# Pacing of the 128 routing-table scatters on the GpSimd queue at the start of the attention-and-experts phase

A Trainium2 kernel in raw Bass, reviewed for correctness before it was run.

## The reference

~~~python
import numpy as np
import jax
import jax.numpy as jnp
def _softmax(x, axis=-1):
    return jax.nn.softmax(x, axis=axis)
def _gelu(x):
    return jax.nn.gelu(x, approximate=True)
def _silu(x):
    return jax.nn.silu(x)
def _sigmoid(x):
    return jax.nn.sigmoid(x)
def _layernorm(x, axis=-1, eps=1e-05):
    m = jnp.mean(x, axis=axis, keepdims=True)
    v = jnp.var(x, axis=axis, keepdims=True)
    return (x - m) / jnp.sqrt(v + eps)
def _scatter_add(tgt, idx, src, axis=0):
    return tgt.at[idx].add(src)
def _segment_sum(src, seg, n):
    return jax.ops.segment_sum(src, seg, n)
kernel_name = 'mk_prb_d1_jaxref_r8_8197c9'
def setup_inputs(seed: int=0):
    np.random.seed(seed)
    _w = jnp.asarray
    def _L0_attn_setup():
        import jax, jax.numpy as jnp
        import numpy as np
        D_MODEL = 256
        H = 16
        D_K = D_MODEL // H
        key = jax.random.key(seed)
        ks = jax.random.split(key, 9)
        b, n, d = (2, 256, D_MODEL)
        s = 1.0 / np.sqrt(d)
        return {'x': jax.random.normal(ks[0], (b, n, d), jnp.float32), 'Wq': jax.random.normal(ks[1], (d, d), jnp.float32) * s, 'bq': jax.random.normal(ks[2], (d,), jnp.float32) * 0.01, 'Wk': jax.random.normal(ks[3], (d, d), jnp.float32) * s, 'bk': jax.random.normal(ks[4], (d,), jnp.float32) * 0.01, 'Wv': jax.random.normal(ks[5], (d, d), jnp.float32) * s, 'bv': jax.random.normal(ks[6], (d,), jnp.float32) * 0.01, 'Wo': jax.random.normal(ks[7], (d, d), jnp.float32) * s, 'bo': jax.random.normal(ks[8], (d,), jnp.float32) * 0.01}
    _L0_attn_in = _L0_attn_setup()
    def _L0_ffn_setup():
        import jax, jax.numpy as jnp
        import numpy as np
        H = 256
        E = 16
        K = 4
        I = 176
        IS = 176 * 2
        B, S = (1, 128)
        key = jax.random.key(seed)
        ks = jax.random.split(key, 9)
        scale = 0.02
        return {'hidden_states': jax.random.normal(ks[0], (B, S, H), dtype=jnp.float32), 'gate_w': jax.random.normal(ks[1], (E, H), dtype=jnp.float32) * scale, 'w_gate': jax.random.normal(ks[2], (E, H, I), dtype=jnp.float32) * scale, 'w_up': jax.random.normal(ks[3], (E, H, I), dtype=jnp.float32) * scale, 'w_down': jax.random.normal(ks[4], (E, I, H), dtype=jnp.float32) * scale, 'sw_gate': jax.random.normal(ks[5], (H, IS), dtype=jnp.float32) * scale, 'sw_up': jax.random.normal(ks[6], (H, IS), dtype=jnp.float32) * scale, 'sw_down': jax.random.normal(ks[7], (IS, H), dtype=jnp.float32) * scale}
    _L0_ffn_in = _L0_ffn_setup()
    _d = {'L0_attn_x': _L0_attn_in['x'], 'L0_attn_Wq': _L0_attn_in['Wq'], 'L0_attn_bq': _L0_attn_in['bq'], 'L0_attn_Wk': _L0_attn_in['Wk'], 'L0_attn_bk': _L0_attn_in['bk'], 'L0_attn_Wv': _L0_attn_in['Wv'], 'L0_attn_bv': _L0_attn_in['bv'], 'L0_attn_Wo': _L0_attn_in['Wo'], 'L0_attn_bo': _L0_attn_in['bo'], 'L0_ffn_gate_w': _L0_ffn_in['gate_w'], 'L0_ffn_w_gate': _L0_ffn_in['w_gate'], 'L0_ffn_w_up': _L0_ffn_in['w_up'], 'L0_ffn_w_down': _L0_ffn_in['w_down'], 'L0_ffn_sw_gate': _L0_ffn_in['sw_gate'], 'L0_ffn_sw_up': _L0_ffn_in['sw_up'], 'L0_ffn_sw_down': _L0_ffn_in['sw_down']}
    _x0 = _d['L0_attn_x']
    _d['L0_attn_x'] = jax.random.normal(jax.random.fold_in(jax.random.key(seed), 1), (4, 1024, 256), dtype=_x0.dtype)
    del _x0
    return _d
def reference(L0_attn_x, L0_attn_Wq, L0_attn_bq, L0_attn_Wk, L0_attn_bk, L0_attn_Wv, L0_attn_bv, L0_attn_Wo, L0_attn_bo, L0_ffn_gate_w, L0_ffn_w_gate, L0_ffn_w_up, L0_ffn_w_down, L0_ffn_sw_gate, L0_ffn_sw_up, L0_ffn_sw_down):
    def _L0_attn_ref(x, Wq, bq, Wk, bk, Wv, bv, Wo, bo):
        import jax, jax.numpy as jnp
        import numpy as np
        D_MODEL = 256
        H = 16
        D_K = D_MODEL // H
        b, n, d = x.shape
        h, dk = (H, D_K)
        def split_heads(t):
            return t.reshape(b, n, h, dk).transpose(0, 2, 1, 3)
        q = split_heads(x @ Wq + bq)
        k = split_heads(x @ Wk + bk)
        v = split_heads(x @ Wv + bv)
        scores = jnp.einsum('bhqd,bhkd->bhqk', q, k) / jnp.sqrt(jnp.float32(dk))
        causal = jnp.tril(jnp.ones((n, n), dtype=bool))
        scores = jnp.where(causal[None, None], scores, -jnp.inf)
        attn = jax.nn.softmax(scores, axis=-1)
        out = jnp.einsum('bhqk,bhkd->bhqd', attn, v)
        out = out.transpose(0, 2, 1, 3).reshape(b, n, d)
        return out @ Wo + bo
    def _L0_ffn_ref(hidden_states, gate_w, w_gate, w_up, w_down, sw_gate, sw_up, sw_down):
        import jax, jax.numpy as jnp
        import numpy as np
        H = 256
        E = 16
        K = 4
        I = 176
        IS = 176 * 2
        B, S = (1, 128)
        orig_shape = hidden_states.shape
        x = hidden_states.reshape(-1, H)
        T = x.shape[0]
        logits = jnp.einsum('th,eh->te', x, gate_w)
        scores = jax.nn.softmax(logits, axis=-1)
        topk_w, topk_idx = jax.lax.top_k(scores, K)
        topk_w = topk_w / jnp.sum(topk_w, axis=-1, keepdims=True)
        combine = jnp.zeros((T, E), dtype=x.dtype)
        combine = combine.at[jnp.arange(T)[:, None], topk_idx].add(topk_w)
        g = jnp.einsum('th,ehi->tei', x, w_gate)
        u = jnp.einsum('th,ehi->tei', x, w_up)
        a = jax.nn.silu(g) * u
        a = a * combine[:, :, None]
        y = jnp.einsum('tei,eih->th', a, w_down)
        sg = x @ sw_gate
        su = x @ sw_up
        y = y + jax.nn.silu(sg) * su @ sw_down
        return y.reshape(orig_shape)
    x = L0_attn_x
    xn = _layernorm(x, axis=-1)
    x = x + _L0_attn_ref(xn, L0_attn_Wq, L0_attn_bq, L0_attn_Wk, L0_attn_bk, L0_attn_Wv, L0_attn_bv, L0_attn_Wo, L0_attn_bo) + _L0_ffn_ref(xn, L0_ffn_gate_w, L0_ffn_w_gate, L0_ffn_w_up, L0_ffn_w_down, L0_ffn_sw_gate, L0_ffn_sw_up, L0_ffn_sw_down)
    return x
_drawn_inputs = setup_inputs
def setup_inputs(seed=0):
    import zlib
    import numpy as np
    out = dict(_drawn_inputs(seed))
    spreads = {}
    factors = {'L0_attn_bq': 64.0,
     'L0_attn_bk': 64.0,
     'L0_attn_bv': 36.409,
     'L0_attn_bo': 39.848,
     'L0_ffn_gate_w': 8.0,
     'L0_ffn_w_gate': 8.0,
     'L0_ffn_w_up': 8.0,
     'L0_ffn_w_down': 7.998,
     'L0_ffn_sw_gate': 2.907,
     'L0_ffn_sw_up': 2.878,
     'L0_ffn_sw_down': 2.875,
     'L0_attn_Wq': 3.5,
     'L0_attn_Wk': 3.512,
     'L0_attn_Wv': 2.761}
    for name, (base, spread) in spreads.items():
        noise = np.random.default_rng([zlib.crc32(name.encode()), seed]).standard_normal(out[name].shape)
        drawn = base * np.exp(spread * noise) if base else spread * noise
        out[name] = jnp.asarray(drawn.astype(out[name].dtype))
    for name, factor in factors.items():
        out[name] = (out[name] * factor).astype(out[name].dtype)
    return out
~~~

## The kernel before

This version passed the check below.

Parts that the change does not touch are left out, as marked.

~~~python
from contextlib import ExitStack
import concourse.bass as bass
from concourse import mybir
F32 = mybir.dt.float32
F16 = mybir.dt.float16
BF16 = mybir.dt.bfloat16
I32 = mybir.dt.int32
U32 = mybir.dt.uint32
ALU = mybir.AluOpType
ACT = mybir.ActivationFunctionType
AX = mybir.AxisListType
P = 128
XS = 64.0
WS = 256.0
HS = 8.0
PASSES = [(0, 0), (0, 1), (1, 0)]
QS = 4.0
ONES = 1024.0
HALVES = 2
TERMS = 3
NB = 3
MASKED = -1e30
LN_EPS = 1e-5
def token_mixer_with_experts(nc, x, wq, bq, wk, bk, wv, bv, wo, bo,
                             gate_w, w_gate, w_up, w_down, sw_gate, sw_up, sw_down, out):
    B, N, D = x.shape
    T = B * N
    E, _, I = w_gate.shape
    SH = sw_gate.shape[1] // I
    EW = E + SH
    H, DK = 16, D // 16
    TOPK = 4
    HC = D // P
    IP = I // 2
    TT = T // P
    CH = 512
    NCH = T // CH
    TPC = CH // P
    HG = H // 4
    NG = B * HG
    KT = N // P
    QC = N // CH
    UT = T * TOPK // P + E
    RS = UT * P
    STK = TERMS * DK
    STM = STK + 2
    VW = 4 * (DK + 1)
# ... lines 48 to 50 left out
    xrow_d = nc.dram_tensor("xrow_d", (T + P, 2 * D), F16).ap()
    xcol_d = nc.dram_tensor("xcol_d", (TT, P, 4 * P), F16).ap()
    q_d = nc.dram_tensor("q_d", (B, HALVES, HG, 2, DK, 2, N), F16).ap()
    k_d = nc.dram_tensor("k_d", (B, HALVES, HG, 2, DK, 2, N), F16).ap()
    v_d = nc.dram_tensor("v_d", (B, HG, P, KT * VW), F32).ap()
    slot_d = nc.dram_tensor("slot_d", (RS, 2), I32).ap()
    acc_d = nc.dram_tensor("acc_d", (T + P, D), F32).ap()
    rsum_d = nc.dram_tensor("rsum_d", (2, 4, N), F32).ap()
    keep = ExitStack()
    with keep:
        def alloc(ctx):
            def sb(name, shape, dt=F32):
                return ctx.enter_context(nc.sbuf_tensor(name, shape, dt))
            def ps(name, shape, dt=F32):
                return ctx.enter_context(nc.psum_tensor(name, shape, dt))
            def sem(name):
                return ctx.enter_context(nc.semaphore(name))
# ... lines 68 to 112 left out
QK_LOADS = 12
# ... lines 114 to 116 left out
def prepare(nc, s):
    D, E, HC, H, DK, TT, TPC, CH, NCH = s.D, s.E, s.HC, s.H, s.DK, s.TT, s.TPC, s.CH, s.NCH
    I, IP, HG, SH = s.I, s.IP, s.HG, s.SH
    MO = D // P
    EPC = E // NCH
    assert EPC == SH == 2 and NCH % 2 == 0 and NCH >= 6 and s.QC == 2 and s.HG == 2 * MO
    with ExitStack() as ctx:
# ... lines 124 to 133 left out
        X = sb("X", [P, 2, TPC, D])
        XN = sb("XN", [P, TPC, D])
        XR = sb("XR", [P, 2, TPC, 2, D], F16)
        XT = sb("XT", [P, 2, TPC, 2, HC, P], F16)
# ... lines 138 to 144 left out
        F = sb("F", [P, 2, CH])
        F2 = sb("F2", [P, 4, HALVES, CH], F16)
        V = sb("V", [P, HG * TPC * 4, DK + 1])
# ... lines 148 to 503 left out
def route(nc, s):
    TT, E, TOPK, UT, RS = s.TT, s.E, s.TOPK, s.UT, s.RS
    with ExitStack() as ctx:
# ... lines 507 to 539 left out
        UC = (UT + P - 1) // P
# ... lines 541 to 591 left out
                last = pe.matmul(te_p[:, c], te16[:, c:c + 1], s.ident16[:, :], start=True, stop=True)
            last.then_inc(mm, 1)
        @block.vector
        def _(dve):
            done = [0]
            def then(ins):
                done[0] += 1
                ins.then_inc(step, 1)
                dve.wait_ge(step, done[0])
            then(dve.tensor_reduce(mx[:, :], s.logits[:, :, :], AX.X, ALU.max))
            then(dve.tensor_tensor(sh[:, :, :], s.logits[:, :, :], per_token(mx), ALU.subtract))
            dve.wait_ge(expd, 1)
            dve.wait_ge(const, 1)
            then(dve.tensor_reduce(sm[:, :], ex[:, :, :], AX.X, ALU.add))
            then(dve.reciprocal(rs[:, :], sm[:, :]))
            then(dve.tensor_tensor(sc[:, :, :], ex[:, :, :], per_token(rs), ALU.mult))
            for t in range(TT):
                last = dve.max(top8[:, t], sc[:, t])
            then(last)
            for t in range(TT):
                last = dve.max_index(idx8[:, t], top8[:, t], sc[:, t])
            then(last)
            then(dve.tensor_copy(idxf[:, :, :], idx8[:, :, 0:TOPK]))
            then(dve.tensor_reduce(tsum[:, :], top8[:, :, 0:TOPK], AX.X, ALU.add))
            then(dve.reciprocal(trec[:, :], tsum[:, :]))
            then(dve.scalar_tensor_tensor(out=s.entry[:, :, :].bitcast(F32)[:, :, 1].rearrange("p (t k) -> p t k", k=TOPK),
                                          in0=top8[:, :, 0:TOPK], scalar=1.0 / (HS * WS),
                                          in1=trec[:, :].rearrange("p (t a) -> p t a", a=1)
                                          .broadcast_to([P, TT, TOPK]), op0=ALU.mult, op1=ALU.mult))
            then(dve.tensor_tensor(hot[:, :, :, :], idxf[:, :, :].rearrange("p t (k a) -> p k t a", a=1)
                                   .broadcast_to([P, TOPK, TT, E]),
                                   iota_e[:, :].rearrange("p (a b e) -> p a b e", a=1, b=1)
                                   .broadcast_to([P, TOPK, TT, E]), ALU.is_equal))
            then(dve.tensor_tensor(m2[:, :, :, :], hot[:, 0:2], hot[:, 2:4], ALU.add))
            dve.tensor_tensor(chosen[:, :, :], m2[:, 0], m2[:, 1], ALU.add).then_inc(mm, 1)
            dve.wait_ge(mm, 3)
            for e in range(E):
                last = dve.tensor_tensor_scan(csum[:, e], cnt_p[:, :, e], zero[:, :], 0.0, ALU.add, ALU.add)
            then(last)
            then(dve.tensor_tensor(exc[:, :, :], csum[:, :, :], cnt_p[:, :, :].rearrange("p t e -> p e t"), ALU.subtract))
            then(dve.tensor_scalar(total_i[:, :], csum[:, :, TT - 1], float(P - 1), None, ALU.add))
            then(dve.tensor_scalar(tiles_i[:, :], total_i[:, :], 7, None, ALU.arith_shift_right))
            then(dve.tensor_copy(tiles_f[:, :], tiles_i[:, :]))
            then(dve.tensor_tensor_scan(tend[:, :], tiles_f[:, :], zero[:, 0:E], 0.0, ALU.add, ALU.add))
            then(dve.tensor_tensor(cmp[:, :, :],
                                   iota_u[:, :].rearrange("p (u a) -> p u a", a=1).broadcast_to([P, UC, E - 1]),
                                   tend[:, 0:E - 1].rearrange("p (a e) -> p a e", a=1).broadcast_to([P, UC, E - 1]),
                                   ALU.is_ge))
            then(dve.tensor_reduce(te[:, :], cmp[:, :, :], AX.X, ALU.add))
            dve.tensor_copy(te16[:, :], te[:, :]).then_inc(mm, 1)
            then(dve.tensor_tensor(base[:, :], tend[:, :], tiles_f[:, :], ALU.subtract))
            then(dve.tensor_scalar(base[:, :], base[:, :], float(P), None, ALU.mult))
            then(dve.tensor_tensor(place[:, :, :], rank_p[:, :, :], exc[:, :, :].rearrange("p e t -> p t e"), ALU.add))
            then(dve.tensor_tensor(place[:, :, :], place[:, :, :],
                                   base[:, :].rearrange("p (a e) -> p a e", a=1).broadcast_to([P, TT, E]), ALU.add))
            then(dve.tensor_tensor(pk[:, :, :, :], place[:, :, :].rearrange("p (a t) e -> p a t e", a=1)
                                   .broadcast_to([P, TOPK, TT, E]), hot[:, :, :, :], ALU.mult))
            then(dve.tensor_reduce(posf[:, :, :].rearrange("p t k -> p k t"), pk[:, :, :, :], AX.X, ALU.add))
            pf = posf[:, :, :].rearrange("p t k -> p (t k)")
            then(dve.tensor_copy(pos_i[:, :], pf))
            then(dve.tensor_scalar(hi_i[:, :], pos_i[:, :], 7, None, ALU.arith_shift_right))
            then(dve.tensor_copy(hi_f[:, :], hi_i[:, :]))
            then(dve.tensor_scalar(pt_f[:, :], pf, float(UT), None, ALU.mult))
            then(dve.scalar_tensor_tensor(out=slot_f[:, :], in0=hi_f[:, :], scalar=1.0 - P * UT, in1=pt_f[:, :],
                                          op0=ALU.mult, op1=ALU.add))
            then(dve.tensor_copy(s.slot_i[:, :], slot_f[:, :]))
            dve.wait_ge(mm, 5)
            dve.tensor_copy(s.tile_e[:, :], te_p[:, :, :].rearrange("p c t -> p (c t)")[:, 0:UT]).then_inc(routed, 1)
def attention_and_experts(nc, s):
    D, N, B, H, DK, HG, NG, KT, QC, CH, TT = s.D, s.N, s.B, s.H, s.DK, s.HG, s.NG, s.KT, s.QC, s.CH, s.TT
    STK, STM, VW = s.STK, s.STM, s.VW
    E, SH, I, IP, HC, UT, TOPK, T = s.E, s.SH, s.I, s.IP, s.HC, s.UT, s.TOPK, s.T
    Qs, Ks, Vs, qk_in, v_in = s.Qs, s.Ks, s.Vs, s.qk_in, s.v_in
    assert N == 2 * CH and HG == 4 and QC == 2
    with ExitStack() as ctx:
        sb, ps, sem = s.alloc(ctx)
        PB = 3
        probs = sb("probs", [P, PB, 4 * CH])
        part = sb("part", [P, 2, 2, 2, 2, KT])
        rmax = sb("rmax", [P, 2, 4 * KT])
        nm = sb("nm", [4 * KT, 2, 2, P], F16)
        oe = sb("oe", [P, QC, CH])
        sums = sb("sums", [P, 4 * N // P])
        recs = sb("recs", [P, 4 * N // P])
        rb = sb("rb", [P, QC, CH])
        OT = sb("OT", [P, HG, N])
        YA = sb("YA", [P, KT, D])
        slots = sb("slots", [P, UT, 2], I32)
        GB, AHEAD = 8, 10
        XG = sb("XG", [P, GB, 2, HC, P], F16)
        XC = sb("XC", [P, 2, 2, HC, P], F16)
        xs = sb("xs", [P, 2, D])
        th = sb("th", [P, I])
        sg = sb("sg", [P, I])
        FB = 3
        hf = sb("hf", [P, FB, I])
        h16 = sb("h16", [IP, 2, 2, 2, P], F16)
        YB = 4
        Y = sb("Y", [P, YB, D])
        smp = ps("smp", [P, 2, CH])
        stp = ps("stp", [P, 2, CH])
        pvp = ps("pvp", [P, CH])
        gup = ps("gup", [P, CH])
        turn = ps("turn", [P, CH])
        outs = ps("outs", [P, 2, D])
        mxp = smp[0:4 * KT, 0, 0:P]
        xp = turn[:, 0:2 * P].bitcast(F16)
        hp = turn[0:IP, 2 * P:4 * P]
        yp = outs[:, 0]
        wop = outs[:, 1]
        last_tiles = [smp[:, 0, 0:D], smp[:, 1, 0:D], stp[:, 0, 0:D], stp[:, 1, 0:D], gup[:, 0:D], turn[:, 0:D], yp,
                      pvp[:, 0:D]]
        SLOTS = 20
        SU = TT * SH
        NV = SU + UT
        TURN, FINISH, RECIPS, OUT0 = 18, 6, 3, 6
        PROJECT_FROM = 8
        def max_pieces():
            out = []
            for j in range(2):
                out += [(j, ((0, 0, P, 0), (2, 0, 3 * P, P))),
                        (j, ((1, 0, 2 * P, 0), (5, CH, 2 * P, 2 * P))),
                        (j, ((3, 0, CH, 0),)), (j, ((4, 0, CH, 0),)), (j, ((5, 0, CH, 0),)),
                        (j, ((6, 0, CH, 0),)), (j, ((7, 0, CH, 0),)), (j, ((7, CH, CH, 0),)),
                        (j, ((4, CH, P, 0), (6, CH, 3 * P, P)))]
            return out
        MAXP = max_pieces()
        MP = len(MAXP)
        STEPS = [(q, t, max(0, t * P - q * CH)) for q in range(QC) for t in range((q + 1) * CH // P)]
        NST = len(STEPS)
        DIAG = [st for st, (q, t, _) in enumerate(STEPS) if t * P >= q * CH]
        SCP = []
        for st, (_, _, q0) in enumerate(STEPS):
            SCP += [(st, (0, 1))] if CH - q0 <= CH // 2 else [(st, (0,)), (st, (1,))]
        assert len(SCP) == SLOTS and MP == TURN
        LAST = [max(n for n, x in enumerate(SCP) if x[0] == st) for st in range(NST)]
        def values_at(n):
            return [st for st in range(NST) if LAST[st] + 1 == n]
        def project_at(g, n):
            k = g % HG * SLOTS + n - PROJECT_FROM
            return k // 2 if g >= HG and k >= 0 and k % 2 == 0 and k // 2 < KT else None
        def fixed_work(g, n):
            st, pairs = SCP[n]
            w = CH - STEPS[st][2]
            work = 100 + len(pairs) * (w * 5 // 12 )
            work += 330 if n < TURN and g + 1 < NG else 0
            work += sum(200 + w * 7 // 6 for w in (CH - STEPS[x][2] for x in values_at(n)))
            return work + (1750 if project_at(g, n) is not None else 0)
        def spread_units():
            halves = []
            for v in range(NV + LAG):
                halves += [(0, v)] * (v < NV) + [(1, v - LAG)] * (v >= LAG)
            cost = [(880 if v < SU else 1200, 980)[h] for h, v in halves]
            every = [(g, n) for g in range(NG) for n in range(SLOTS)]
            per_slot = (sum(cost) + sum(fixed_work(g, n) for g, n in every)) / (len(every) - SPARE)
            first, second, i, used = {}, {}, 0, 0
            for k, x in enumerate(every):
                used += fixed_work(*x)
                for _ in range(2):
                    if i < len(halves) and used + cost[i] / 2 <= per_slot * (k + 1) and x not in (first, second)[halves[i][0]]:
                        (first, second)[halves[i][0]][x] = halves[i][1]
                        used += cost[i]
                        i += 1
            assert i == len(halves)
            return first, second
        LAG, SPARE = 2, 4
        FIRST, SECOND = spread_units()
        second_slot = {v: g * SLOTS + n for (g, n), v in SECOND.items()}
        def half_after(b, h):
            last = (b + 1) * HG * SLOTS + PROJECT_FROM + h * KT + KT - 2
            return max(v - 1 - SU for v in range(SU + 1, NV) if second_slot[v] <= last)
        HALF_AFTER = {half_after(b, h): (b, h) for b in range(B - 1) for h in range(2)}
        assert len(HALF_AFTER) == 2 * (B - 1)
        def adds_before(r):
            return r // 2 + (0 if r % 2 else 1 + sum(1 for k in HALF_AFTER if k < r))
        def adds_before_half(b, h):
            k = half_after(b, h)
            return 1 + k // 2 + 1 + sum(1 for x in HALF_AFTER if x < k)
        ALL_ADDS = (1 + UT // 2 + len(HALF_AFTER), UT // 2)
        a_const = sem("a_const")
        smax_done = sem("smax_done"); red_done = sem("red_done"); rmax_done = sem("rmax_done")
        mT_done = sem("mT_done"); nm_a = sem("nm_a"); nm_done = sem("nm_done"); nm_in = sem("nm_in")
        st_done = sem("st_done"); exp_done = sem("exp_done"); pv_done = sem("pv_done"); oe_done = sem("oe_done")
        sums_in = sem("sums_in"); rec_done = sem("rec_done"); rec_st = sem("rec_st"); rb_in = sem("rb_in")
        ot_done = sem("ot_done"); wo_done = sem("wo_done"); ya_done = sem("ya_done")
        scattered = sem("scattered"); sl_in = sem("sl_in")
        xg_in = [sem(f"xg_in{i}") for i in range(GB)]
        xc_in = [sem("xc_in0"), sem("xc_in1")]; xs_in = [sem("xs_in0"), sem("xs_in1")]
        xp_done = sem("xp_done"); xc_done = sem("xc_done"); gu_done = sem("gu_done"); th_done = sem("th_done")
        sg_done = sem("sg_done"); hf_done = sem("hf_done"); hT_done = sem("hT_done"); hh_done = sem("hh_done"); hl_done = sem("hl_done")
        y_done = sem("y_done"); yo_done = sem("yo_done"); added = [sem("added0"), sem("added1")]; merged = sem("merged"); cleared = sem("cleared"); masked = sem("masked")
        out_st = [sem(f"out_st{i}") for i in range(YB)]
        block = ctx.enter_context(nc.Block())
        @block.gpsimd
        def _(pool):
            pool.memset(part[:, :, 1], -3.0e38).then_inc(a_const, 1)
            pool.memset(YA[:, 0], 0.0).then_inc(a_const, 1)
            pool.wait_ge(a_const, 2)
            pool.dma_start(s.out[T:T + P, :], YA[:, 0]).then_inc(added[0], 16)
            for i in range(TT * TOPK):
                pool.indirect_dma_start(s.slot_d, bass.IndirectOffsetOnAxis(ap=s.slot_i[:, i:i + 1], axis=0),
                                        s.entry[:, i, :], None).then_inc(scattered, 16)
            pool.wait_ge(scattered, 16 * TT * TOPK)
            pool.dma_start(slots[:, :, :].rearrange("p u a -> p (u a)"),
                           s.slot_d.rearrange("(p u) a -> p (u a)", p=P)).then_inc(sl_in, 16)
            pool.wait_ge(sl_in, 16)
            def gather(r):
                q = r % GB
                if r >= GB:
                    pool.wait_ge(xp_done, r - GB + 1)
                pool.indirect_dma_start(XG[:, q].rearrange("p a c t -> p (a c t)"), None, s.xrow_d,
                                        bass.IndirectOffsetOnAxis(ap=slots[:, r, 0:1], axis=0)).then_inc(xg_in[q], 16)
            def scatter_add(r):
                pool.wait_ge(yo_done, TT + r + 1)
                if adds_before(r):
                    pool.wait_ge(added[r % 2], 16 * adds_before(r))
                pool.indirect_dma_start((s.out, s.acc_d)[r % 2], bass.IndirectOffsetOnAxis(ap=slots[:, r, 0:1], axis=0),
                                        Y[:, r % YB], None, compute_op=ALU.add).then_inc(added[r % 2], 16)
            def add_attention(b, h, adds):
                t0 = h * KT // 2
                pool.wait_ge(ya_done, b * KT + t0 + KT // 2)
                pool.wait_ge(added[0], 16 * adds)
                row = (b * KT + t0) * P
                pool.dma_start(s.out[row:row + CH, :].rearrange("(t p) d -> p t d", p=P),
                               YA[:, t0:t0 + KT // 2], accum_op=ALU.add).then_inc(added[0], 16)
            for r in range(GB):
                gather(r)
            for i in range(YB):
                pool.wait_ge(out_st[i], 16 * TT // YB)
            pool.wait_ge(cleared, 16)
            for r in range(UT):
                if r == 0:
                    for x in range(GB, AHEAD):
                        gather(x)
                scatter_add(r)
                if r + AHEAD < UT:
                    gather(r + AHEAD)
                if r in HALF_AFTER:
                    b, h = HALF_AFTER[r]
                    add_attention(b, h, adds_before_half(b, h))
            for c in range(2):
                pool.wait_ge(added[c], 16 * ALL_ADDS[c])
            for b in range(B):
                b = B - 1 - b
                pool.dma_start(s.out[b * N:(b + 1) * N, :], s.acc_d[b * N:(b + 1) * N, :],
                               accum_op=ALU.add, max_dma_last_dim=8192).then_inc(merged, 16)
                if b == B - 1:
                    pool.wait_ge(merged, 16)
            for h in range(2):
                add_attention(B - 1, h, ALL_ADDS[0])
            pool.wait_ge(merged, 16 * B)
            pool.wait_ge(added[0], 16 * (ALL_ADDS[0] + 2))
        @block.sync
        def _(sp):
            def send_max(g):
                sp.wait_ge(nm_done, g + 1)
                for e in range(2):
                    for a in range(2):
                        row = 64 * e + STK + a
                        sp.dma_start(Qs[row:row + 1, g % NB].rearrange("o j (t q) -> o (j t) q", q=P),
                                     nm[2 * KT * e:2 * KT * (e + 1), g % 2, a, :]).then_inc(nm_in, 16)
            def send_sums(g):
                sp.wait_ge(oe_done, QC * (g + 1))
                for h in range(4):
                    sp.dma_start(sums[32 * h:32 * h + 32, :],
                                 oe[32 * h + DK:32 * h + DK + 1].rearrange("o q (p c) -> o (q p) c", p=32 // QC))\
                        .then_inc(sums_in, 16)
            def spread_reciprocals(g):
                sp.wait_ge(rec_done, g + 1)
                sp.dma_start(s.rsum_d[g % 2].rearrange("h (p c) -> (h p) c", p=32), recs[:, :]).then_inc(rec_st, 16)
                sp.wait_ge(rec_st, 16 * (g + 1))
                for h in range(4):
                    sp.dma_start(rb[32 * h:32 * h + 32].rearrange("p q c -> p (q c)"),
                                 s.rsum_d[g % 2, h:h + 1, :].broadcast_to([32, N])).then_inc(rb_in, 16)
            def shared_columns(t):
                if t >= 2:
                    sp.wait_ge(gu_done, SH * (t - 1))
                sp.dma_start(XC[:, t % 2].rearrange("p a c t -> p (a c t)"), s.xcol_d[t]).then_inc(xc_in[t % 2], 16)
            def shared_rows(t):
                if t >= 2:
                    sp.wait_ge(yo_done, t - 1)
                sp.dma_start(xs[:, t % 2], s.xf[t * P:(t + 1) * P, :]).then_inc(xs_in[t % 2], 16)
            def store_shared(t):
                sp.wait_ge(yo_done, t + 1)
                sp.dma_start(s.out[t * P:(t + 1) * P, :], Y[:, t % YB]).then_inc(out_st[t % YB], 16)
            def after_first(v):
                if v < SU and v % SH == SH - 1 and v // SH + 2 < TT:
                    shared_columns(v // SH + 2)
            def after_second(v):
                if 0 < v <= SU and (v - 1) % SH == SH - 1:
                    t = (v - 1) // SH
                    store_shared(t)
                    if t + 2 < TT:
                        shared_rows(t + 2)
            sp.wait_ge(a_const, 2)
            sp.dma_start(s.acc_d.rearrange("(t p) d -> p t d", p=P),
                         YA[:, 0:1].broadcast_to([P, TT + 1, D])).then_inc(cleared, 16)
            for t in range(2):
                shared_columns(t)
                shared_rows(t)
            send_max(0)
            for g in range(NG):
                for n in range(SLOTS):
                    if n == 0 and g + 2 < NG:
                        if g:
                            sp.wait_ge(st_done, SLOTS * g)
                        load_keys_and_queries(sp, s, g + 2)
                    if n == 1 and g:
                        send_sums(g - 1)
                    if n == 1 and g + 2 < NG:
                        if g:
                            sp.wait_ge(pv_done, NST * g)
                        load_values(sp, s, g + 2)
                    if n == RECIPS + 1 and g:
                        spread_reciprocals(g - 1)
                    if n == TURN and g + 1 < NG:
                        send_max(g + 1)
                    if (g, n) in FIRST:
                        after_first(FIRST[g, n])
                    if (g, n) in SECOND:
                        after_second(SECOND[g, n])
            send_sums(NG - 1)
            spread_reciprocals(NG - 1)
            for i in range(YB):
                sp.wait_ge(out_st[i], 16 * TT // YB)
        @block.tensor
        def _(pe):
            def masks(banks, col, mask, halves):
                for a, begin, end in halves:
                    for e in range(2):
                        rows = slice(64 * e, 64 * e + 64)
                        last = pe.matmul(banks[:, e, col + begin:col + end], s.idh[rows, a], mask[rows, a, begin:end],
                                         start=False, stop=True, tile_position=(64 * e, 0), skip_group_check=True)
                return last
            def max_piece(g, m, banks, reduced):
                j, blocks = MAXP[m]
                buf = g % NB
                if m == 0:
                    pe.wait_ge(qk_in[buf], 16 * QK_LOADS * (g // NB + 1))
                    if g:
                        pe.wait_ge(nm_done, g)
                if reduced > 0:
                    pe.wait_ge(red_done, reduced)
                for i, (t, k0, w, col) in enumerate(blocks):
                    for e in range(2):
                        rows = slice(64 * e, 64 * e + STK)
                        last = pe.matmul(banks[:, e, col:col + w], Qs[rows, buf, j, t * P:(t + 1) * P],
                                         Ks[rows, buf, j, k0:k0 + w], start=i == 0, stop=k0 + w <= t * P,
                                         tile_position=(64 * e, 0), skip_group_check=True)
                for t, k0, w, col in blocks:
                    if k0 + w == (t + 1) * P:
                        last = masks(banks, col + w - P, s.maskq, ((0, 0, P), (1, P // 2, P)))
                last.then_inc(smax_done, 1)
            def turn_max(g):
                pe.wait_ge(rmax_done, g + 1)
                pe.transpose(mxp, rmax[:, g % 2, :], s.ident[:, :]).then_inc(mT_done, 1)
            def score_piece(g, n):
                st, pairs = SCP[n]
                q, t, q0 = STEPS[st]
                w = CH - q0
                buf = g % NB
                if n == 0:
                    pe.wait_ge(nm_in, 64 * (g + 1))
                if SLOTS * g + n:
                    pe.wait_ge(exp_done, SLOTS * g + n)
                for i, j in enumerate(pairs):
                    for e in range(2):
                        rows = slice(64 * e, 64 * e + STM)
                        last = pe.matmul(stp[:, e, i * w:(i + 1) * w], Ks[rows, buf, j, t * P:(t + 1) * P],
                                         Qs[rows, buf, j, q * CH + q0:(q + 1) * CH], start=i == 0, stop=True,
                                         tile_position=(64 * e, 0), skip_group_check=True)
                last.then_inc(st_done, 1)
            def values(g, st):
                q, t, q0 = STEPS[st]
                w = CH - q0
                buf = g % NB
                if st == 0:
                    pe.wait_ge(v_in[buf], 16 * (g // NB + 1))
                if t == 0 and g + q:
                    pe.wait_ge(oe_done, QC * g + q)
                if st in DIAG:
                    pe.wait_ge(masked, len(DIAG) * g + DIAG.index(st) + 1)
                else:
                    pe.wait_ge(exp_done, SLOTS * g + LAST[st] + 1)
                for h in range(4):
                    o = t * VW + h * (DK + 1)
                    last = pe.matmul(pvp[32 * h:32 * h + 32, q0:CH], Vs[:, buf, o:o + 2 * DK],
                                     probs[:, st % PB, h * w:(h + 1) * w], start=t == 0,
                                     stop=t == (q + 1) * CH // P - 1, tile_position=(0, 32 * h))
                last.then_inc(pv_done, 1)
            def project_groups(bank, t, begin, end):
                for hg in range(begin, end):
                    last = pe.matmul(bank, OT[:, hg, t * P:(t + 1) * P], s.woP[:, hg, :],
                                     start=hg == 0, stop=hg == HG - 1)
                return last
            def project(b, t, youts):
                if t == 0:
                    pe.wait_ge(ot_done, QC * HG * (b + 1))
                if b * KT + t:
                    pe.wait_ge(ya_done, b * KT + t)
                pe.wait_ge(yo_done, youts)
# ... lines 993 to 1282 left out
_INS = ["L0_attn_x", "L0_attn_Wq", "L0_attn_bq", "L0_attn_Wk", "L0_attn_bk", "L0_attn_Wv", "L0_attn_bv",
        "L0_attn_Wo", "L0_attn_bo", "L0_ffn_gate_w", "L0_ffn_w_gate", "L0_ffn_w_up", "L0_ffn_w_down",
        "L0_ffn_sw_gate", "L0_ffn_sw_up", "L0_ffn_sw_down"]
def kernel(**inputs):
# ... lines 1287 to 1292 left out
    for name in _INS:
        a = _np.ascontiguousarray(inputs[name])
        arrays[name] = a
        args.append(nc.dram_tensor(name, a.shape, _mybir.dt.from_np(a.dtype), kind="ExternalInput").ap())
    b, n, d = inputs["L0_attn_x"].shape
    args.append(nc.dram_tensor("out_0", (b * n + P, d), _mybir.dt.from_np(_np.dtype("float32")),
# ... lines 1299 to 1303 left out
~~~

## The change

The GpSimd program writes every (token, choice) entry into `slot_d` with one indirect DMA per column of `slot_i`, 128 in all. The change limits how many of these are outstanding. From the third scatter on, the queue waits on `scattered` until all but the latest one are counted, so at most two are in flight while descriptor generation still overlaps data movement. The full wait before `slots` is read back stays as it was.

~~~diff
--- before.py
+++ after.py
@@ -788,8 +788,10 @@
             pool.memset(YA[:, 0], 0.0).then_inc(a_const, 1)
             pool.wait_ge(a_const, 2)
             pool.dma_start(s.out[T:T + P, :], YA[:, 0]).then_inc(added[0], 16)
             for i in range(TT * TOPK):
+                if i >= 2:
+                    pool.wait_ge(scattered, 16 * (i - 1))
                 pool.indirect_dma_start(s.slot_d, bass.IndirectOffsetOnAxis(ap=s.slot_i[:, i:i + 1], axis=0),
                                         s.entry[:, i, :], None).then_inc(scattered, 16)
             pool.wait_ge(scattered, 16 * TT * TOPK)
             pool.dma_start(slots[:, :, :].rearrange("p u a -> p (u a)"),
~~~

## The check

The check is the build for the chip, then a run in the instruction-level simulator with its race detector on. The run must end, and the outputs must be finite and agree with the reference within bounds. The ways it can end:

A. it passes
B. a data race: two accesses to the same memory (SBUF, PSUM or DRAM) that nothing orders, a PSUM bank conflict among them
C. a semaphore race: a wait that different increments can meet, or an increment or clear that is not ordered with a wait and can change what the wait sees
D. deadlock or hang: instructions wait on each other for ever, whether the build finds the cycle, the simulator stops, or the run times out
E. NaN or inf turns up in an output or on the way
F. wrong values: finite, but they differ from the reference by more than the check allows
G. a read of memory that was never written or still holds another tile's data, or an access out of bounds
H. the build refuses the kernel: no space, an operand or instruction that the hardware rules do not allow, or a check of the builder such as low-precision accumulation
I. the chip stops the program with an error

## The review, before the run

**What changes.** Only the first loop of the gpsimd block changes. With T = 4096, TT = 32 and TOPK = 4, it issues 128 scatters, each `.then_inc(scattered, 16)`. The new line is `pool.wait_ge(scattered, 16 * (i - 1))` for `i >= 2`.

**The semaphore `scattered` (least trusted).** Walk the trips:
- i = 0 and i = 1: scatters S0 and S1 are issued with no wait. Both are in flight and up to 32 increments are pending.
- i = 2: the wait is for 16. The author means "S0 is done", but S1 increments the same semaphore and is already outstanding. S1 alone can supply 16, or the two can supply parts of it.
- i = 3: the wait is for 32, while S0, S1 and S2 (48 increments) have been issued. Since the wait at 16 did not establish which scatter landed, any mix can satisfy 32.
- In general, i scatters are issued before the wait for 16·(i−1). That leaves 16 increments of slack on every one of the 126 new waits.

Nothing orders S(i−1)'s increment with the wait. The DMAs share a queue, but that does not order their completions. The Trainium skill's page "DMA: Bandwidth & Descriptors" describes this arithmetic: two transfers in flight on one semaphore can fill each other's count, and it asks for one semaphore per in-flight slot.

Other places in the kernel avoid this ambiguity:
- `xg_in` has GB = 8 semaphores, `xc_in` and `xs_in` have two each, and `out_st` has YB = 4.
- `scatter_add` waits for the full prior count of `added[r % 2]` before it adds another increment.
- In the merge loop, `if b == B - 1: pool.wait_ge(merged, 16)` stands before the next transfer is issued, so that 16 has one meaning.
- The old scatter loop had only the total wait, which every increment must meet.

The new wait is the only one in the code shown whose value different increments can meet. A race detector that checks semaphores should stop at i = 2. Two semaphores indexed by `i % 2`, each waited on for its own earlier scatters, would give the same depth without ambiguity.

**Does it corrupt data?** No.
- Each scatter reads its own columns of `slot_i` and `entry`, written in the earlier `route` phase, and nothing in this loop reuses a buffer.
- Destination rows are distinct positions by construction of `place`, and this part is unchanged.
- The readback into `slots` still follows `pool.wait_ge(scattered, 16 * TT * TOPK)`, that is 2048 = 128 × 16. Only complete delivery can meet it.
- The values stay as before even if a pacing wait passes early, so a failure here would be a semaphore report rather than wrong numbers.

**Deadlock.** At trip i, 16·i increments have been issued and 16·(i−1) are needed, so each wait can always be met. The wait depends only on earlier DMAs of the same program. Other engines wait longer for `xg_in`, but nothing in this loop waits on them.

**Other GpSimd semaphores.**
- `a_const` is 2 from two memsets. It is unaffected.
- `added[0]` gets its first 16 from the pad-row store before the loop. Its waits are unchanged.
- `sl_in` has one DMA and its waits are for 16. It is safe.

**Build, memory and numerics.** No allocation, shape, dtype or operand changes. Up to 126 wait instructions are added, with a largest new value of 16·126 = 2016, below the 2048 already used. No new PSUM access or uninitialised read appears.

**What could make it pass.** A detector that treats one software queue as completing in order, or that judges semaphores only by the data they protect, would accept this. The per-slot semaphores and the early `merged` wait argue against it.

Chances: A 14%, B 2%, C 80%, D 1%, E 0.5%, F 1%, G 0.5%, H 0.5%, I 0.5%.

Forecast: C.

## The result

The version failed with a semaphore race.

~~~text
SemaphoreRace: Pool (I-3666) waits for semaphore $180 scattered >= 16, which can be met by Pool (I-3660) (incremented it to 16) and also by Pool (I-3663) (incremented it to 32): on hardware the wait may pass after either.
~~~

## The repair

A later version passed the same check. Against the failing version:

~~~diff
--- before.py
+++ after.py
@@ -768,38 +768,39 @@
             k = half_after(b, h)
             return 1 + k // 2 + 1 + sum(1 for x in HALF_AFTER if x < k)
         ALL_ADDS = (1 + UT // 2 + len(HALF_AFTER), UT // 2)
         a_const = sem("a_const")
         smax_done = sem("smax_done"); red_done = sem("red_done"); rmax_done = sem("rmax_done")
         mT_done = sem("mT_done"); nm_a = sem("nm_a"); nm_done = sem("nm_done"); nm_in = sem("nm_in")
         st_done = sem("st_done"); exp_done = sem("exp_done"); pv_done = sem("pv_done"); oe_done = sem("oe_done")
         sums_in = sem("sums_in"); rec_done = sem("rec_done"); rec_st = sem("rec_st"); rb_in = sem("rb_in")
         ot_done = sem("ot_done"); wo_done = sem("wo_done"); ya_done = sem("ya_done")
-        scattered = sem("scattered"); sl_in = sem("sl_in")
+        scattered = [sem("scattered0"), sem("scattered1")]; sl_in = sem("sl_in")
         xg_in = [sem(f"xg_in{i}") for i in range(GB)]
         xc_in = [sem("xc_in0"), sem("xc_in1")]; xs_in = [sem("xs_in0"), sem("xs_in1")]
         xp_done = sem("xp_done"); xc_done = sem("xc_done"); gu_done = sem("gu_done"); th_done = sem("th_done")
         sg_done = sem("sg_done"); hf_done = sem("hf_done"); hT_done = sem("hT_done"); hh_done = sem("hh_done"); hl_done = sem("hl_done")
         y_done = sem("y_done"); yo_done = sem("yo_done"); added = [sem("added0"), sem("added1")]; merged = sem("merged"); cleared = sem("cleared"); masked = sem("masked")
         out_st = [sem(f"out_st{i}") for i in range(YB)]
         block = ctx.enter_context(nc.Block())
         @block.gpsimd
         def _(pool):
             pool.memset(part[:, :, 1], -3.0e38).then_inc(a_const, 1)
             pool.memset(YA[:, 0], 0.0).then_inc(a_const, 1)
             pool.wait_ge(a_const, 2)
             pool.dma_start(s.out[T:T + P, :], YA[:, 0]).then_inc(added[0], 16)
             for i in range(TT * TOPK):
                 if i >= 2:
-                    pool.wait_ge(scattered, 16 * (i - 1))
+                    pool.wait_ge(scattered[i % 2], 16 * (i // 2))
                 pool.indirect_dma_start(s.slot_d, bass.IndirectOffsetOnAxis(ap=s.slot_i[:, i:i + 1], axis=0),
-                                        s.entry[:, i, :], None).then_inc(scattered, 16)
-            pool.wait_ge(scattered, 16 * TT * TOPK)
+                                        s.entry[:, i, :], None).then_inc(scattered[i % 2], 16)
+            for i in range(2):
+                pool.wait_ge(scattered[i], 16 * TT * TOPK // 2)
             pool.dma_start(slots[:, :, :].rearrange("p u a -> p (u a)"),
                            s.slot_d.rearrange("(p u) a -> p (u a)", p=P)).then_inc(sl_in, 16)
             pool.wait_ge(sl_in, 16)
             def gather(r):
                 q = r % GB
                 if r >= GB:
                     pool.wait_ge(xp_done, r - GB + 1)
                 pool.indirect_dma_start(XG[:, q].rearrange("p a c t -> p (a c t)"), None, s.xrow_d,
                                         bass.IndirectOffsetOnAxis(ap=slots[:, r, 0:1], axis=0)).then_inc(xg_in[q], 16)
~~~

## Why

**The fault.** It lies in the pair of lines the change added, together with the increment they rely on:

`if i >= 2:`
`pool.wait_ge(scattered, 16 * (i - 1))`

Every scatter ends in `.then_inc(scattered, 16)` on the same semaphore, and trip i reaches its wait with i scatters already issued. The wait asks for 16·(i−1) out of 16·i pending or delivered increments. One whole scatter's worth is left over, and nothing says whose it is.

**The message, counted out.**
- Trips 0 and 1 issue the first two scatters with no wait.
- Trip 2 waits for 16·(2−1) = 16. No other trip waits on `scattered` for 16, so I-3666 is this wait.
- I-3660 "incremented it to 16" and I-3663 "incremented it to 32". They are the first two increments of `scattered`, the scatters of trips 0 and 1.
- Both have been issued when the wait starts, and no line makes the second depend on the first landing. The value 16 can therefore come from either, which is what the tool reports.

The same slack of 16 stands at each of the other 125 new waits. The message names only the first, and no run shows the others being reported. The version before the change passed because its only wait on `scattered` was the total, `16 * TT * TOPK` = 2048, which needs every increment.

**The repair.** It makes `scattered` a list of two semaphores, and all its changes belong together:
- `.then_inc(scattered[i % 2], 16)` sends even and odd scatters to different semaphores.
- `pool.wait_ge(scattered[i % 2], 16 * (i // 2))` waits on the semaphore the coming scatter will use. Before trip i that semaphore has had exactly i // 2 scatters: one at i = 2 (wait 16), one at i = 3 (wait 16), two at i = 4 (wait 32). The wait asks for everything issued on it, so there is no slack and only one set of increments can meet it.
- The next increment of that semaphore is issued after the wait, on the same queue, so no later scatter can fill the count.
- The final loop waits on each semaphore for `16 * TT * TOPK // 2` = 1024, which is 64 scatters of 16. Together they cover all 128 before `slots` is read back.

The diff contains no unrelated line.

This cures the fault and does not only silence the check. After the wait at trip i, scatter i−2 is known to have landed, and by the earlier waits every scatter before it of the same parity. The earlier scatters of the other parity, up to i−3, were waited for one trip before. Only scatter i−1 may still be in flight, so the depth of two now holds.

Dropping the new waits also passes, since that is the version before the change, but it gives up the limit on outstanding scatters.

**Not settled.** No run shows timing, so whether pacing the scatters gains anything is open.

## On a chip

By the Trainium skill's DMA page, a wait on a semaphore shared by two DMAs in flight can pass before the earlier one has landed, so the limit of two outstanding scatters is not guaranteed on a chip. From the code no wrong data should follow: the loop reuses no buffer and the read of `slot_d` still waits for the full 2048. Whether more scatters in flight would hurt in some other way is shown by nothing here, though the version before the change set no limit and passed the check.

## The review in hindsight

The review was right, down to the trip. The deciding step was to set increments issued against the value awaited: "i scatters are issued before the wait for 16·(i−1). That leaves 16 increments of slack on every one of the 126 new waits." It then refused to let the shared queue stand in for an order ("The DMAs share a queue, but that does not order their completions").

Comparing with the kernel's own habit also helped: `xg_in`, `xc_in` and `out_st` have one semaphore per slot, and the first transfer on `merged` is waited for before the next is issued.

It kept the semaphore question apart from the data question, closing the second with the unchanged total wait, and so chose C and not B or F. The two semaphores indexed by `i % 2` that it proposed are what the repair uses. No real flaw stands out.

## What to carry to other kernels

When a wait is added to limit DMAs in flight, count the increments already issued on that semaphore at the wait. If the awaited value is smaller than that count, and no earlier wait or other order settles which increments make it up, different DMAs can meet it and the wait does not say which one landed. One way to keep a limit of k in flight is k semaphores used in turn, each waited on for all its earlier increments before its next DMA is issued. Sharing a queue is no substitute, because DMAs on one queue need not complete in order.
